# A change to a kernel

A Trainium2 kernel in raw Bass. Each change is traced through the code before it is run; then its result is given, and at the end why.

## The inputs

From the reference program:

~~~python
kernel_name = 'mk_prb_d2_jaxref_r4_9a1ab1'
~~~

The reference program's inputs, by name, type and shape:

~~~text
L0_attn_x: float32 [4, 1024, 256]
L0_attn_Wq: float32 [256, 256]
L0_attn_Wk: float32 [256, 256]
L0_attn_Wv: float32 [256, 256]
L0_ffn_Wr: float32 [256, 8]
L0_ffn_br: float32 [8]
L0_ffn_W1: float32 [8, 256, 1024]
L0_ffn_b1: float32 [8, 1024]
L0_ffn_W2: float32 [8, 1024, 256]
L0_ffn_b2: float32 [8, 256]
L1_attn_W_qkv: float32 [256, 768]
L1_attn_W_out: float32 [256, 256]
L1_ffn_W_r: float32 [256, 256]
L1_ffn_W_k: float32 [256, 256]
L1_ffn_W_v: float32 [256, 256]
L1_ffn_mu_r: float32 [256]
L1_ffn_mu_k: float32 [256]
~~~

## The kernel

This version passes the check below. Parts that the changes do not touch are left out, as marked.

~~~python
from contextlib import ExitStack
import concourse.bass as bass
from concourse import mybir
F32 = mybir.dt.float32
F32R = mybir.dt.float32r
F16 = mybir.dt.float16
BF16 = mybir.dt.bfloat16
I32 = mybir.dt.int32
U32 = mybir.dt.uint32
ALU = mybir.AluOpType
ACT = mybir.ActivationFunctionType
X = mybir.AxisListType.X
ds = bass.ds
P = 128
# ... lines 15 to 21 left out
        self.B, self.T, self.D = x.shape
        self.E, _, self.H = W1.shape
        self.N = self.B * self.T
        self.DC = self.D // P
# ... lines 26 to 44 left out
    def sb(name, shape, dt=F32):
        return ctx.enter_context(nc.sbuf_tensor(name, shape, dt))
    s.x_acc = sb("x_acc", [P, s.NT * s.D])
    s.ident = sb("ident", [P, P])
# ... lines 49 to 72 left out
    s.ps = ctx.enter_context(nc.psum_tensor("ps", [P, 8, 512], F32))
# ... lines 74 to 76 left out
def rows_of(a):
    first = 0
# ... lines 79 to 101 left out
def norm_route_attend(nc, s, x, Wq, Wk, Wv, Wr, br, b1, W1, W2, xn_rows):
    B, BT, NT, D, DC, E, K, T, MT = s.B, s.BT, s.NT, s.D, s.DC, s.E, s.K, s.T, s.MT
    ps = s.ps
    with ExitStack() as ctx:
        def sb(name, shape, dt=F32):
            return ctx.enter_context(nc.sbuf_tensor(name, shape, dt))
# ... lines 108 to 123 left out
        Q = 32
# ... lines 125 to 160 left out
        const_ready, numbers_ready = sem("const_ready"), sem("numbers_ready")
# ... lines 162 to 228 left out
        def _(pool):
            pool.memset(wr[:, :, :], 0.0).then_inc(padded, 1)
            pool.memset(brc[:, :], 0.0).then_inc(padded, 1)
            pool.memset(s.ident[:, :], 0.0).then_inc(const_ready, 1)
            pool.memset(ident_b[:, :], 0.0).then_inc(const_ready, 1)
            pool.memset(above[:, :], 0.0).then_inc(const_ready, 1)
            pool.memset(earlier[:, :], 1.0).then_inc(const_ready, 1)
            pool.memset(ones[:, :], 1.0).then_inc(const_ready, 1)
            pool.memset(s.eps[:, :], EPS).then_inc(const_ready, 1)
            pool.iota(tile_no[:, :], [[1, max(s.COUNTS)]], base=0, channel_multiplier=0,
                      allow_small_or_imprecise_dtypes=True).then_inc(const_ready, 1)
            pool.iota(rank8[:, :], [[-1, E]], base=E, channel_multiplier=0,
                      allow_small_or_imprecise_dtypes=True).then_inc(const_ready, 1)
            pool.wait_ge(const_ready, 8)
            for m in (s.ident, ident_b):
                pool.affine_select(out=m[:, :], in_=m[:, :], compare_op=ALU.not_equal, fill=1.0, base=0,
                                   pattern=[[-1, P]], channel_multiplier=1).then_inc(const_ready, 1)
            pool.affine_select(out=above[:, :], in_=above[:, :], compare_op=ALU.is_ge, fill=MASKED, base=0,
                               pattern=[[-1, P]], channel_multiplier=1).then_inc(const_ready, 1)
            pool.affine_select(out=earlier[:, :], in_=earlier[:, :], compare_op=ALU.is_gt, fill=0.0, base=0,
                               pattern=[[1, P]], channel_multiplier=-1).then_inc(const_ready, 1)
# ... lines 250 to 263 left out
        def _(pe):
            pe.wait_ge(const_ready, 12)
            pe.wait_ge(small_loaded, 16 * (2 + P // Q))
            pe.transpose(ps[:, 7, 0:E * s.HC], b1r[:, :], s.ident[0:E * s.HC, 0:E * s.HC]).then_inc(w_turned, 1)
            def turn_tokens(b):
                for q in range(4):
                    half, c = q // 2, q % 2
                    if c == 0:
                        pe.wait_ge(xn_ready, b + 1 + (half if b == 0 else 1))
# ... lines 273 to 326 left out
            def project(b, results):
                for n in results:
# ... lines 329 to 331 left out
                    if n < NZ:
                        m, half = n // 2, n % 2
# ... lines 334 to 422 left out
        def _(act):
            act.wait_ge(const_ready, 12)
# ... lines 425 to 436 left out
            def turned_out(b):
                for q in range(4):
                    act.wait_ge(turned, 4 * b + q + 1)
                    at = slice(q // 2 * 512, (q // 2 + 1) * 512)
                    act.activation(xnT(b, q % 2, at), ps[:, q, :], ACT.Copy).then_inc(xnT_ready, 1)
# ... lines 442 to 455 left out
            act.activation(s.b1T[:, :], ps[:, 7, 0:E * s.HC], ACT.Copy).then_inc(b1_ready, 1)
            act.wait_ge(small_loaded, 16 * (2 + P // Q))
# ... lines 458 to 463 left out
            act.activation(wh[:, :, :], w3[:, 2], ACT.Copy).then_inc(wh_ready, 1)
# ... lines 465 to 469 left out
            act.activation(xh[:, 0], xnT_early[:, :, 0:T], ACT.Copy).then_inc(xh_ready, 1)
# ... lines 471 to 495 left out
            def attend(b, first, last):
# ... lines 497 to 503 left out
                def turned_hi(a):
# ... lines 505 to 507 left out
                    act.activation(pTh[:, a % 2, 0:n, :].rearrange("p j q -> p (j q)"),
                                   ps[:, 4:6, :].rearrange("p h k -> p (h k)")[:, 0:n * P], ACT.Copy).then_inc(pT_hi, 1)
# ... lines 510 to 535 left out
        def _(dve):
            V = nc.vector
            dve.sem_inc(attended, 2)
            dve.wait_ge(const_ready, 12)
# ... lines 540 to 583 left out
            V.scalar_tensor_tensor(al[:, :, :], ps[:, 7, :].rearrange("p (c d) -> p c d", c=DC), D ** -0.5,
                                   ah[:, :, :].bitcast(F32), ALU.mult, ALU.subtract).then_inc(al_ready, 1)
# ... lines 586 to 627 left out
            V.tensor_tensor(R[6], R[3], R[4], ALU.add).then_inc(picked, 1)
# ... lines 629 to 722 left out
            def sum_tokens(group, bank):
# ... lines 724 to 726 left out
                else:
                    dve.wait_ge(table_added, group)
                    V.tensor_tensor(token_sums, token_sums, found_in(bank), ALU.add).then_inc(table_added, 1)
            def tokens_of_rows():
                dve.wait_ge(table_added, len(GROUPS))
                V.tensor_scalar(s.row_tokens[:, :], token_sums, float(MIDDLE), None, ALU.add).then_inc(tabled, 1)
            def tiles_of_experts():
                for n in range(3):
                    count, at = s.COUNTS[n], s.FIRST_TILE[n]
                    op = V.tensor_tensor(cmp[:, at:at + count, :],
                                         tile_no[:, 0:count].unsqueeze(2).to_broadcast([P, count, E - 1]),
                                         size_ends[:, n, 1:E].unsqueeze(1).to_broadcast([P, count, E - 1]), ALU.is_ge)
                then(op)
                then(V.tensor_reduce(cnt[:, :], cmp[:, :, :], X, ALU.add))
                V.tensor_copy(s.tile_expert[:, 0:MT], cnt[:, :]).then_inc(routed, 1)
            def attend(b, first, last):
                def row_max(a):
                    dve.wait_ge(score_mm, NS * b + a + 1)
                    for q, i, _ in rows_of(a):
                        op = V.tensor_reduce(neg_max[:, i:i + 1], score_columns(a, q, i), X, ALU.max, negate=True)
# ... lines 747 to 754 left out
                def add_attention(a):
# ... lines 756 to 762 left out
                    for q, i, _ in rows_of(a):
                        op = V.scalar_tensor_tensor(x_tile(b * BT + i), ps[:, 6 + a % 2, q * D:(q + 1) * D],
                                                    row_inv[:, i:i + 1], x_tile(b * BT + i), ALU.mult, ALU.add)
# ... lines 766 to 773 left out
                for a in range(NS):
                    if a + 1 < NS:
                        row_max(a + 1)
                    if first and a == 0:
                        rank()
                    if first and a == 1:
                        count_twos_and_ones()
                    if first and a == 2:
                        compare_ranks()
                    if first and a == 3:
                        place_tokens(0)
                        place_tokens(1)
                    if first and a == 4:
# ... lines 787 to 795 left out
                    if first and a == 0:
                        count_fours()
                    if first and a == 1:
                        place_experts()
                    if first and a == 2:
# ... lines 801 to 884 left out
def experts(nc, s, W1, W2, b1, b2, W_qkv, W_r, W_k, W_v, xn_rows, expert_out):
    D, DC, E, H, HC, MT = s.D, s.DC, s.E, s.H, s.HC, s.MT
    NQ = HC // 2
    ps = s.ps
    with ExitStack() as ctx:
        def sb(name, shape, dt=F32):
            return ctx.enter_context(nc.sbuf_tensor(name, shape, dt))
# ... lines 892 to 920 left out
        def y_rows(tile, first, n):
            return (s.rows[:, 1 - tile.parity, first:first + n] if tile.is_last()
                    else y[:, tile.parity, first:first + n, :])
        kh, kl = s.last_keys
        kh_ready, kl_ready = s.projecting[0:2]
        def key_half(n):
            return slice(n * 512, (n + 1) * 512)
        block = ctx.enter_context(nc.Block())
        @block.sync
        def _(sp):
            def load(tile):
                e = tile.expert(sp)
                if not tile.is_first():
                    if tile.lead is None:
                        sp.wait_ge(w1_lo, NQ * (tile.j - 1))
                        sp.wait_ge(w2_lo, NQ * (tile.j - 1))
# ... lines 937 to 980 left out
        def _(pe):
# ... lines 982 to 985 left out
            def turn_rows(tile):
                pe.wait_ge(s.rows_loaded[tile.parity], 16 * tile.parts_loaded)
                for c in range(DC):
                    for part in range(tile.parts):
                        mm = pe.transpose(turned_rows(tile)[:, c, part * P:(part + 1) * P],
                                          rows_part(s, tile, part)[:, c * P:(c + 1) * P], s.ident[:, :])
                mm.then_inc(rows_turned, 1)
            def up(tile, w):
                u = tile.parity
                for n in range(tile.chunks):
                    k = w * tile.chunks + n
                    if k % 2 == 0:
                        pe.wait_ge(w1_lo, NQ * tile.j + k // 2 + 1)
                    ws = slice(k * P, (k + 1) * P)
# ... lines 1000 to 1004 left out
            def down(tile, w):
# ... lines 1006 to 1009 left out
                for n in range(tile.chunks):
                    k = w * tile.chunks + n
                    if k % 2 == 0:
                        pe.wait_ge(w2_lo, NQ * tile.j + k // 2 + 1)
                    for part in range(tile.parts):
                        rs = slice(n * tile.size + part * P, n * tile.size + (part + 1) * P)
# ... lines 1016 to 1018 left out
            def up_rows(tile, half):
                u, cols = tile.parity, slice(half * 512, (half + 1) * 512)
                pe.wait_ge(w1_lo, NQ * tile.j + 2 * half + 2)
                for c in range(DC):
                    mm = three(ps[:, half, :], xTh[:, c, 0:P], xTl[:, c, 0:P], w1h[:, u, c, cols], w1l[:, u, c, cols],
                               c == 0, c == DC - 1)
                mm.then_inc(rows_up, 1)
            def turn_hidden(tile, half):
                pe.wait_ge(biased, 2 * tile.of_kind + half + 1)
                if half:
                    pe.wait_ge(h_lo, tile.unit)
                for n in range(4):
                    mm = pe.transpose(ps[:, 2 + half, n * P:(n + 1) * P], h32[:, half, n * P:(n + 1) * P], s.ident[:, :])
# ... lines 1032 to 1065 left out
        def _(act):
            def split(tile, q):
                cols = slice(q * H // NQ, (q + 1) * H // NQ)
# ... lines 1069 to 1071 left out
                act.activation(w1h[:, u, :, cols], w1raw[u][:, :, cols], ACT.Copy).then_inc(w1_hi, 1)
            def turned_hi(tile):
                act.wait_ge(rows_turned, tile.j + 1)
                act.activation(xTh[:, :, 0:tile.size], turned_rows(tile), ACT.Copy).then_inc(xT_hi, 1)
            first = ExpertTile(s, None, 0)
            split(first, 0)
            turned_hi(first)
            for q in range(1, NQ):
                split(first, q)
            def one_block(tile):
                later = tile.following()
                for q in range(NQ):
                    split(later, q)
                for half in range(2):
                    act.wait_ge(up_mm, tile.unit + half + 1)
                    act.activation(hh[:, half, :], ps[:, 2 + half, :], ACT.Relu).then_inc(h_hi, 1)
                turned_hi(later)
            def body(tile):
# ... lines 1090 to 1093 left out
                for w in range(tile.units):
# ... lines 1095 to 1098 left out
                    for n in range(tile.chunks):
                        cols = slice(n * tile.size, (n + 1) * tile.size)
# ... lines 1101 to 1104 left out
                    act.activation(hh[:, slot, 0:tile.width], h32[:, at, 0:tile.width], ACT.Copy).then_inc(h_hi, 1)
                    if tile.is_last():
                        if 1 <= w < 3:
                            act.activation(kh[:, :, key_half(w - 1)], s.xnT_last[:, :, key_half(w - 1)], ACT.Copy
# ... lines 1109 to 1122 left out
        def _(dve):
            V = nc.vector
            def split1(tile, q):
                dve.wait_ge(w1_hi, NQ * tile.j + q + 1)
                cols = slice(q * H // NQ, (q + 1) * H // NQ)
# ... lines 1128 to 1130 left out
            def split2(tile, q):
                ks = slice(2 * q, 2 * q + 2)
# ... lines 1133 to 1136 left out
                dve.wait_ge(w2_hi, NQ * tile.j + q + 1)
                V.tensor_tensor(w2l[:, u, ks], w2raw[u][:, ks], w2h[:, u, ks].bitcast(F32), ALU.subtract
                                ).then_inc(w2_lo, 1)
            def turned_lo(tile):
                dve.wait_ge(xT_hi, tile.j + 1)
                at = (slice(None), slice(None), slice(0, tile.size))
                V.tensor_tensor(xTl[at], turned_rows(tile), xTh[at].bitcast(F32), ALU.subtract).then_inc(xT_lo, 1)
            first = ExpertTile(s, None, 0)
            split1(first, 0)
            turned_lo(first)
            for q in range(1, NQ):
                split1(first, q)
            def add_bias(tile):
# ... lines 1150 to 1153 left out
                for half in range(0, tile.parts, 2):
                    n = min(tile.parts - half, 2)
                    bank = 7 if tile.kind == 2 else 4
                    op = V.tensor_tensor(y_rows(tile, half, n),
                                         ps[:, bank:bank + n, half // 2 * D:(half // 2 + 1) * D],
                                         b2row[:, tile.b2_slot, :].unsqueeze(1).to_broadcast([P, n, D]), ALU.add)
                op.then_inc(y_done, 1)
            def bias_rows(tile, half):
                dve.wait_ge(rows_up, 2 * tile.of_kind + half + 1)
                if half == 0:
                    dve.wait_ge(b1_loaded, 16 * tile.of_kind + 16)
                V.tensor_tensor(h32[:, half, :], ps[:, half, :], b1row[:, half * 512:(half + 1) * 512], ALU.add
                                ).then_inc(biased, 1)
            def one_block(tile):
# ... lines 1168 to 1173 left out
                for half in range(2):
                    dve.wait_ge(h_hi, tile.unit + half + 1)
                    V.scalar_tensor_tensor(hl[:, half, :], ps[:, 2 + half, :], 0.0, hh[:, half, :].bitcast(F32),
# ... lines 1177 to 1182 left out
            def body(tile):
# ... lines 1184 to 1188 left out
                for w in range(tile.units):
                    slot = w % 4
                    dve.wait_ge(h_hi, tile.unit + w + 1)
                    at = slice(0, tile.width)
# ... lines 1193 to 1221 left out
def combine_and_layer1(nc, s, expert_out, W_out, mu_r, mu_k, rope_cos, rope_sin, out):
    B, BT, D, DC, T, K = s.B, s.BT, s.D, s.DC, s.T, s.K
    HD = rope_cos.shape[1]
    HP = P // HD
    NG = BT // 2
    LOADS = 1 + 2 * DC + 2
    HB = T // 2
    ps = s.ps
    with ExitStack() as ctx:
        def sb(name, shape, dt=F32):
            return ctx.enter_context(nc.sbuf_tensor(name, shape, dt))
# ... lines 1233 to 1240 left out
        with ExitStack() as attention_only:
            def parts(name, shape):
                return [attention_only.enter_context(nc.sbuf_tensor(name + half, shape, F32R)) for half in "hl"]
# ... lines 1244 to 1250 left out
        oT, att = sb("oT", [P, DC, T]), sb("att", [P, BT, D])
        prob = qk[:, :, :, :].rearrange("p u j e -> p u (j e)")
        ah, al, wh, wl = (s.folded[:, n] for n in range(4))
        row_sum, row_inv, neg_max = sb("row_sum1", [P, BT]), sb("row_inv1", [P, BT]), sb("neg_max1", [P, BT])
        rot, straight = (s.shared[:, n, :].rearrange("p (u j d) -> p u j d", u=2, j=2) for n in range(2))
# ... lines 1256 to 1263 stand in the diff
        xh = sb("xh1", [P, DC, T], F32R)
        xl = s.folded[:, :, :, :].rearrange("p n c d -> p (n c d)").rearrange("p (c t) -> p c t", c=DC)
        wT = sb("wT", [P, 3, DC, D])
# ... lines 1267 to 1272 stand in the diff
        stats_done, mv_done, std_done, rstd_done, shift_done, xn_ready = (sem(n) for n in (
            "stats_done1", "mv_done1", "std_done1", "rstd_done1", "shift_done1", "xn_ready1"))
        turned, xnT_ready, mu_ready = sem("turned1"), sem("xnT_ready1"), sem("mu_ready")
        k_scaled, r_scaled, k_mixed, r_mixed = sem("k_scaled"), sem("r_scaled"), sem("k_mixed"), sem("r_mixed")
        qkv_mm, qkv_out, rotated, straight_done, summed, clipped, exp_done, feat_done = (sem(n) for n in (
            "qkv_mm", "qkv_out", "rotated", "straight_done", "summed", "clipped", "exp_done1", "feat_done"))
        k_mm, k_out, squared, r_mm, gate_ready = (sem(n) for n in ("k_mm", "k_out", "squared", "r_mm", "gate_ready"))
        qT_mm, qT_ready, kv_mm, kv_ready, v_mm, gated = (sem(n) for n in (
            "qT_mm", "qT_ready", "kv_mm", "kv_ready", "v_mm", "gated"))
        nd_mm, den_step, att_ready, att_turned, oT_ready = (sem(n) for n in (
            "nd_mm", "den_step", "att_ready", "att_turned", "oT_ready"))
# ... lines 1284 to 1290 left out
        def pair_of_tiles(bank):
            return bank.rearrange("p (j d) -> p j d", j=2)
# ... lines 1293 to 1299 left out
        def turns(b, u):
            i, size, count = units(b)[u]
            return [(c, 2 * u + c, slice(0, size * P), slice(i * P, (i + size) * P), 2 * (count - 1) + c + 1)
# ... lines 1303 to 1341 left out
        def _(pool):
            def gather_beside(b):
                beside = [(qkv_mm, NG * b + n + 1) for n in range(NG)]
                beside += [(k_mm, 4 * b + 1), (k_mm, 4 * b + 3), (r_mm, NG * b + 1), (r_mm, NG * b + 3)]
                for start, size, count in units(b):
                    pool.wait_ge(combined, count)
                    for i in range(start, start + size):
                        product, count = beside[i]
                        pool.wait_ge(product, count)
# ... lines 1351 to 1361 left out
            pool.memset(same_head[:, :], 1.0).then_inc(const_ready, 1)
            pool.memset(xnT[:, :, 0:1], 0.0).then_inc(const_ready, 1)
            pool.memset(v1[:, :, :, :, Q:Q + 1], 1.0).then_inc(const_ready, 1)
            heads = same_head[:, :].rearrange("p (h f) -> p h f", f=HD)
            pool.wait_ge(const_ready, 3)
            pool.affine_select(out=heads, in_=heads, compare_op=ALU.is_ge, fill=0.0, base=0,
                               pattern=[[-HD, HP], [0, HD]], channel_multiplier=1).then_inc(const_ready, 1)
# ... lines 1369 to 1376 stand in the diff
                for n in range(NG):
                    if b == B - 1:
                        pool.wait_ge(gated, NG * b + n + 1)
                        pool.tensor_tensor(x_tile(b * BT + 2 * n, 2), x_tile(b * BT + 2 * n, 2),
                                           gate[:, 2 * n:2 * n + 2, :].rearrange("p j d -> p (j d)"), ALU.add
                                           ).then_inc(gate_added, 1)
                        continue
                    pool.wait_ge(out_added, NG * b + n + 1 + NG)
                    pool.tensor_tensor(x_tile(b * BT + 2 * n, 2), x_tile(b * BT + 2 * n, 2),
                                       gate[:, 2 * n:2 * n + 2, :].rearrange("p j d -> p (j d)"), ALU.add
# ... lines 1387 to 1393 left out
        def _(pe):
            pe.wait_ge(s.later_loaded, 16 * 4)
            for n in range(3):
                for c in range(DC):
                    for d in range(DC):
                        mm = pe.transpose(ps[:, 4 + n, c * D + d * P:c * D + (d + 1) * P],
                                          s.wraw[:, n, d, c * P:(c + 1) * P], s.ident[:, :])
            mm.then_inc(weights_turned, 1)
            def turn(b, u):
                i, size, count = units(b)[u]
                hold(pe, xn_ready, count, passed)
                for c, bank, cols, _, _ in turns(b, u):
                    for k in range(size):
                        mm = pe.transpose(ps[:, bank, cols.start + k * P:cols.start + (k + 1) * P],
                                          xn[:, i + k, c * P:(c + 1) * P], s.ident[:, :])
                    mm.then_inc(turned, 1)
            def product(dst, lhsT, rhs):
                pe.matmul(dst, lhsT(0), rhs(0), start=True, stop=False)
                return pe.matmul(dst, lhsT(1), rhs(1), start=False, stop=True)
# ... lines 1413 to 1418 left out
            def tile_of(i):
                return slice(i * P, (i + 1) * P)
            def half_of(h):
                return slice(h * HB, (h + 1) * HB)
# ... lines 1423 to 1426 left out
            def project(results):
                for n in results:
# ... lines 1429 to 1431 left out
                    if n < NZ:
                        m, half = n // 2, n % 2
                        pe.wait_ge(kl_ready, LAST + half + 1)
                        at = slice(half * 512, (half + 1) * 512)
                        for c in range(DC):
                            mm = three(bank, ah[:, c, tile_of(m)], al[:, c, tile_of(m)], kh[:, c, at], kl[:, c, at],
                                       c == 0, c == DC - 1)
                    else:
                        for j in range(2):
                            at = tile_of(2 * (n - NZ) + j)
# ... lines 1442 to 1445 left out
            def scores(a):
                if a < 2:
                    pe.wait_ge(proj_lo, PROJECTED + NZ + 1 + 2 * a)
                for q, i, _ in rows_of(a):
                    L = (i + 1) * P
                    for h in range((L + 511) // 512):
                        w = min(512, L - 512 * h)
                        bank, ks = ps[:, 2 * (a % 2) + q + h, 0:w], slice(512 * h, 512 * h + w)
                        for c in range(DC):
                            three(bank, zh[:, c, tile_of(i)], zl[:, c, tile_of(i)], kh[:, c, ks], kl[:, c, ks],
# ... lines 1456 to 1459 left out
            def turn_rows(a):
# ... lines 1461 to 1465 left out
                for q, i, first_block in rows_of(a):
                    for j in range(i + 1):
                        n = first_block + j
                        mm = pe.transpose(ps[:, 4 + n // 4, (n % 4) * P:(n % 4 + 1) * P],
                                          prob[:, a % 2, 512 * q + j * P:512 * q + (j + 1) * P], s.ident[:, :])
# ... lines 1471 to 1499 left out
            def body(b, first, last):
                pe.wait_ge(out_added, NG * b + NG - 1)
                for n in range(NG):
                    if first and n < 2:
# ... lines 1504 to 1510 left out
                    for j in range(2):
                        i = 2 * n + j
                        ah, al = (lambda c: xh[:, c, tile_of(i)]), (lambda c: xl[:, c, tile_of(i)])
# ... lines 1514 to 1520 left out
                for n in range(4):
# ... lines 1522 to 1524 left out
                    product(ps[:, n, :], lambda c: wT[:, 1, c, tile_of(m)], lambda c: xkT[:, c, half_of(h)]
# ... lines 1526 to 1528 left out
                for n in range(NG):
                    for j in range(2):
                        mm = product(ps[:, 4 + n, j * D:(j + 1) * D], lambda c: xrT[:, c, tile_of(2 * n + j)],
                                     lambda c: wT[:, 0, c, :])
                    mm.then_inc(r_mm, 1)
                for n in range(4):
# ... lines 1535 to 1538 left out
                    for i in range(4):
                        mm = pe.transpose(ps[:, n, tile_of(i)], feat[:, 4 * h + i, tile_of(c)], s.ident[:, :])
                    mm.then_inc(qT_mm, 1)
                pe.wait_ge(gate_ready, NG * b + 2)
                for c in range(DC):
                    for i in range(BT):
                        for q in range(NQ):
                            of = slice(D + c * P + q * Q, D + c * P + (q + 1) * Q)
                            mm = pe.matmul(ps[q * Q:(q + 1) * Q, 4 + c, 0:Q + 1], feat[:, i, of], v1[:, i, c, q, :],
                                           start=(i == 0), stop=(i == BT - 1))
# ... lines 1549 to 1576 stand in the diff
                    for n in (2 * h, 2 * h + 1):
                        for j in range(2):
                            mm = product(ps[:, 4 + n, j * D:(j + 1) * D], lambda c: oT[:, c, tile_of(2 * n + j)],
                                         lambda c: wout[:, c, :])
                        mm.then_inc(out_mm, 1)
                pe.wait_ge(squared, 4 * b + 4)
                pe.wait_ge(gate_ready, NG * b + NG)
# ... lines 1584 to 1594 stand in the diff
                    turn(b + 1, 0)
                project_out(1)
                if not last:
                    turn(b + 1, 1)
            attend_last()
            pe.wait_ge(loaded, 16 * LOADS)
            sequences(pe, body)
        @block.scalar
        def _(act):
            def deviation(b, u):
                i, size, count = units(b)[u]
                act.wait_ge(mv_done, count)
                at = slice(i, i + size)
# ... lines 1608 to 1615 left out
            def turned_out(b, u):
                for c, bank, cols, tokens, count in turns(b, u):
                    act.wait_ge(turned, count)
                    at = slice(1 + tokens.start, 1 + tokens.stop)
                    act.activation(xnT[:, c, at], ps[:, bank, cols], ACT.Copy).then_inc(xnT_ready, 1)
                    act.wait_ge(xnT_ready, count)
                    act.activation(xh[:, c, tokens], xnT[:, c, at], ACT.Copy).then_inc(xh_ready, 1)
# ... lines 1623 to 1628 left out
            def project_hi(results):
                for n in results:
                    act.wait_ge(proj_mm, PROJECTED + n + 1)
                    if n < NZ:
                        act.activation(z_half(zh, n), ps[:, bank_of(n), :], ACT.Copy).then_inc(proj_hi, 1)
                    else:
                        act.activation(v_pair(vh, n), pair_of_tiles(ps[:, bank_of(n), :]), ACT.Copy
# ... lines 1636 to 1642 left out
            def turned_hi(a):
                act.wait_ge(prob_turned, ATTENDED + a + 1)
                act.wait_ge(attended, ATTENDED + a + 1)
                act.activation(pTh[:, a % 2, 0:blocks_of(a), :].rearrange("p j q -> p (j q)"), turned_columns(a), ACT.Copy
                               ).then_inc(pT_hi, 1)
            act.wait_ge(weights_turned, 1)
            act.activation(wT[:, 0:2].rearrange("p n c d -> p n (c d)"), ps[:, 4:6, :], ACT.Copy)
            act.activation(wT[:, 2].rearrange("p c d -> p (c d)"), ps[:, 6, :], ACT.Copy, scale=0.5
# ... lines 1651 to 1653 left out
            act.activation(wqkvh[:, :, :], s.wqkv, ACT.Copy).then_inc(wh_ready, 1)
# ... lines 1655 to 1669 left out
            act.wait_ge(const_ready, 3)
# ... lines 1671 to 1674 left out
            def body(b, first, last):
                def features(n):
                    two = feat[:, 2 * n:2 * n + 2, :]
                    act.wait_ge(summed, NG * b + n + 1 + 2)
                    act.activation(two, straight[:, n % 2], ACT.Relu, scale=-1.0).then_inc(clipped, 1)
                    act.wait_ge(clipped, NG * b + n + 1)
                    act.activation(two, two, ACT.Exp, scale=-1.0).then_inc(exp_done, 1)
                if not first:
                    act.wait_ge(nd_mm, NG * b)
                scaled(b)
                for n in range(NG):
                    act.wait_ge(qkv_mm, NG * b + n + 1)
                    act.wait_ge(summed, NG * b + n + 1)
                    for j in range(2):
                        bank = ps[:, (4 + 3 * n + j) % 8, :]
                        act.activation(qk[:, n % 2, j, 0:D], bank[:, 0:D], ACT.Copy, scale=HD ** -0.5)
                        act.activation(qk[:, n % 2, j, D:2 * D], bank[:, D:2 * D], ACT.Copy)
                    act.activation(v1[:, 2 * n:2 * n + 2].rearrange("p j c q f -> p (j c q) f")[:, :, 0:Q],
                                   ps[:, (6 + 3 * n) % 8, :].rearrange("p (g f) -> p g f", f=Q), ACT.Copy
# ... lines 1694 to 1696 left out
                def relu(n):
                    act.wait_ge(k_mm, 4 * b + n + 1)
                    m, h = n // 2, n % 2
                    at = act_k[:, m, h * HB:(h + 1) * HB]
                    act.activation(at, ps[:, n, :], ACT.Relu).then_inc(k_out, 1)
                def square(n):
                    act.wait_ge(k_out, 4 * b + n + 1)
                    m, h = n // 2, n % 2
                    at = act_k[:, m, h * HB:(h + 1) * HB]
# ... lines 1706 to 1710 left out
                if not first:
                    act.wait_ge(final, NG * b)
                for n in range(NG):
                    act.wait_ge(r_mm, NG * b + n + 1)
                    act.activation(gate[:, 2 * n:2 * n + 2, :], pair_of_tiles(ps[:, 4 + n, :]), ACT.Tanh, scale=0.5
# ... lines 1716 to 1718 left out
                for n in range(4):
                    act.wait_ge(qT_mm, 4 * b + n + 1)
                    h, c = n // 2, n % 2
                    act.activation(qT[:, c, h * HB:(h + 1) * HB], ps[:, n, :], ACT.Copy).then_inc(qT_ready, 1)
                if not last:
                    deviation(b + 1, 0)
                    normalized(b + 1, 0)
                for m in range(4):
                    h, c = m // 2, m % 2
# ... lines 1728 to 1734 stand in the diff
                    act.wait_ge(r_mixed, b + 1)
                    turned_out(b + 1, 0)
                    turned_out(b + 1, 1)
            sequences(act, body)
        @block.vector
        def _(dve):
# ... lines 1741 to 1748 left out
            def add_rows(b, u, k):
                start, size, count = units(b)[u]
                for i in range(start, start + size):
# ... lines 1752 to 1754 left out
                    op = V.scalar_tensor_tensor(x_tile(t), s.picked_rows[:, i, k, :], s.gates[:, ds(K * t + k, 1)],
                                                x_tile(t), ALU.mult, ALU.add)
# ... lines 1757 to 1775 left out
            def scales(b, u):
                i, size, count = units(b)[u]
                at = slice(i, i + size)
# ... lines 1779 to 1781 left out
                V.scalar_tensor_tensor(shift[:, at], mv[:, at, 0], -1.0, rstd[:, at], ALU.mult, ALU.mult
                                       ).then_inc(shift_done, 1)
            def project_lo(results):
                for n in results:
# ... lines 1786 to 1789 left out
                    else:
                        V.tensor_tensor(v_pair(vl, n), pair_of_tiles(ps[:, bank_of(n), :]), v_pair(vh, n).bitcast(F32),
                                        ALU.subtract).then_inc(proj_lo, 1)
            def row_max(a):
                dve.wait_ge(score_mm, ATTENDED + a + 1)
                for q, i, _ in rows_of(a):
                    op = V.tensor_reduce(neg_max[:, i:i + 1], score_columns(a, q, i), X, ALU.max, negate=True)
# ... lines 1797 to 1803 left out
            def add_attention(a):
# ... lines 1805 to 1809 left out
                for q, i, _ in rows_of(a):
                    op = V.scalar_tensor_tensor(x_tile(LAST * BT + i), ps[:, 6 + a % 2, q * D:(q + 1) * D],
                                                row_inv[:, i:i + 1], x_tile(LAST * BT + i), ALU.mult, ALU.add)
# ... lines 1813 to 1842 left out
            def body(b, first, last):
                def mix(dst, m, scaled, done):
                    dve.wait_ge(scaled, b + 1)
                    for c in range(DC):
                        op = V.scalar_tensor_tensor(dst[:, c, :], xnT[:, c, 0:T], rest_of_mu[:, m, c:c + 1],
                                                    dst[:, c, :], ALU.mult, ALU.add)
                    op.then_inc(done, 1)
                def turn_by_position(n):
# ... lines 1851 to 1854 left out
                    V.tensor_tensor(a.rearrange("p j (h f) -> p j h f", f=HD),
                                    qk[:, n % 2].rearrange("p j (h f) -> p j h f", f=HD),
                                    cos[:, 2 * n:2 * n + 2, :].unsqueeze(2).to_broadcast([P, 2, 2 * D // HD, HD]),
                                    ALU.mult).then_inc(straight_done, 1)
                    src = qk[:, n % 2].rearrange("p j (h f) -> p j h f", f=HD)
                    dst = rot[:, n % 2].rearrange("p j (h f) -> p j h f", f=HD)
                    for half in range(2):
                        to = slice(half * HD // 2, (half + 1) * HD // 2)
                        fro = slice((1 - half) * HD // 2, (2 - half) * HD // 2)
                        table = sin[:, 2 * n:2 * n + 2, to].unsqueeze(2).to_broadcast([P, 2, 2 * D // HD, HD // 2])
                        op = V.tensor_tensor(dst[:, :, :, to], src[:, :, :, fro], table, ALU.mult)
# ... lines 1866 to 1868 left out
                    V.tensor_tensor(a, a, rot[:, n % 2], ALU.add).then_inc(summed, 1)
                def feature(n):
                    dve.wait_ge(exp_done, NG * b + n + 1)
                    two = feat[:, 2 * n:2 * n + 2, :]
                    V.scalar_tensor_tensor(two, straight[:, n % 2], 0.0, two, ALU.max, ALU.add).then_inc(feat_done, 1)
                mix(xkT, 1, k_scaled, k_mixed)
                mix(xrT, 0, r_scaled, r_mixed)
                turn_by_position(0)
                for n in range(1, NG):
                    turn_by_position(n)
                    feature(n - 1)
                feature(NG - 1)
# ... lines 1881 to 1911 stand in the diff
                apply_gate(0)
                apply_gate(1)
                divide(0)
                divide(1)
                apply_gate(2)
# ... lines 1917 to 1923 left out
                for n in range(NG):
# ... lines 1925 to 1928 left out
                        dve.wait_ge(gate_added, n + 1)
                    V.tensor_tensor(x_tile(b * BT + 2 * n, 2), x_tile(b * BT + 2 * n, 2), ps[:, 4 + n, :], ALU.add
                                    ).then_inc(last_final if last else out_added, 1)
                if not last:
                    turned_lo(b + 1, 1)
# ... lines 1934 to 1939 stand in the diff
    s = Shapes(t["L0_attn_x"], t["L0_ffn_W1"])
    xn_rows = nc.dram_tensor("xn_rows", [s.N, s.D], F32, kind="Internal").ap()
    expert_out = nc.dram_tensor("expert_out", [s.ROWS, s.D], F32, kind="Internal").ap()
    with ExitStack() as ctx:
        s.ctx = ctx
# ... lines 1945 to 1972 left out
def kernel(**inputs):
# ... lines 1974 to 1977 left out
    _, T, D = inputs["L0_attn_x"].shape
# ... lines 1979 to 1988 left out
~~~

## The check

Each version is built for the chip and then run in the instruction-level simulator with its race detector on. The run must end, and the outputs must be finite and agree with the reference within bounds. A version can fail by a data race, a semaphore race, a deadlock, NaN or inf, wrong values, a read of memory that it has not written, or a refusal by the build. The simulator fills memory that was never written with NaN and refuses most reads of bytes that still belong to an earlier tile.

## Change 1, to the kernel above

~~~diff
--- before.py
+++ after.py
@@ -1256,8 +1256,9 @@
         Q, NQ = 32, P // 32
         v1 = sb("v1", [P, BT, DC, NQ, Q + 1])
         qT = xkT
-        kv = sb("kv", [P, DC, P + HP])
-        same_head, head_of = sb("same_head", [P, P]), sb("head_of", [P, HP])
+        HQ = Q // HD
+        kv = sb("kv", [P, DC, Q + HQ])
+        same_head, same_in_strip = sb("same_head", [P, P]), sb("same_in_strip", [P, Q])
         picked = sb("picked", [P, BT, K], U32)
         wout = sb("wout", [P, DC, D])
         wqkvh, wqkvl = sb("wqkvh", [P, DC, 3 * D], F32R), sb("wqkvl", [P, DC, 3 * D], F32R)
@@ -1267,6 +1268,15 @@
         mu, rest_of_mu = sb("mu", [P, 2, DC]), sb("rest_of_mu", [P, 2, DC])
         cos, sin = sb("cos", [P, BT, HD]), sb("sin", [P, BT, HD])
         den = sb("den", [P, 2, 2, DC, HP])
+        def quotient_columns(i, c, q):
+            at = ((i % 4) * DC + c) * (Q + HQ)
+            return ps[:, 4 * (1 - i // 4) + q, at:at + Q + HQ]
+        def quotients_of(n):
+            first = 4 * (1 - n // 2)
+            at = n % 2 * 2 * DC * (Q + HQ)
+            return ps[:, first:first + NQ, at:at + 2 * DC * (Q + HQ)].rearrange("p q (m f) -> p m q f", f=Q + HQ)
+        def turned_bank(h, c):
+            return (6 if h == 0 else 2) + c
         loaded, const_ready, weights_turned, weights_ready, passed = (sem(n) for n in (
             "loaded", "const_ready1", "weights_turned", "weights_ready", "passed1"))
         first_added, combined = sem("first_added"), sem("combined")
@@ -1369,8 +1379,6 @@
             pool.wait_ge(const_ready, 4)
             pool.affine_select(out=heads, in_=heads, compare_op=ALU.is_gt, fill=0.0, base=HD,
                                pattern=[[HD, HP], [0, HD]], channel_multiplier=-1).then_inc(const_ready, 1)
-            pool.wait_ge(const_ready, 5)
-            pool.tensor_copy(head_of[:, :], heads[:, :, 0]).then_inc(const_ready, 1)
             for i in range(1, BT):
                 gather_from_copy(i)
             def finish(b):
@@ -1549,28 +1557,29 @@
                 mm.then_inc(kv_mm, 1)
                 def mix_values(pairs):
                     for n in pairs:
-                        if n == 2:
-                            pe.wait_ge(qT_ready, 4 * b + 2)
+                        pe.wait_ge(qT_ready, 4 * b + n + 1)
                         for j in range(2):
-                            mm = product(ps[:, (6 + n) % 8, j * D:(j + 1) * D],
+                            mm = product(ps[:, n, j * D:(j + 1) * D],
                                          lambda c: act_k[:, c, tile_of(2 * n + j)], lambda c: wT[:, 2, c, :])
                         mm.then_inc(v_mm, 1)
-                def quotients(pairs):
-                    for n in pairs:
-                        if n >= 2:
-                            pe.wait_ge(gated, NG * b + 2 * (n - 1))
-                        for i in (2 * n, 2 * n + 1):
-                            for c in range(DC):
-                                mm = pe.matmul(ps[:, (2 + i) % 8, c * (P + HP):(c + 1) * (P + HP)],
-                                               qT[:, c, tile_of(i)], kv[:, c, :], start=True, stop=True)
-                        mm.then_inc(nd_mm, 1)
+                def quotients(half):
+                    if half:
+                        pe.wait_ge(gated, NG * b + NG)
+                    for i in range(4 * half, 4 * half + 4):
+                        for c in range(DC):
+                            for q in range(NQ):
+                                of = slice(q * Q, (q + 1) * Q)
+                                mm = pe.matmul(quotient_columns(i, c, q), qT[of, c, tile_of(i)], kv[of, c, :],
+                                               start=True, stop=True)
+                    mm.then_inc(nd_mm, 1)
                 def turn_attention(h):
                     pe.wait_ge(att_ready, NG * b + 2 * (h + 1))
                     if h:
                         pe.wait_ge(oT_ready, 4 * b + 2)
                     for c in range(DC):
                         for i in range(4):
-                            mm = pe.transpose(ps[:, 2 + c, tile_of(i)], att[:, 4 * h + i, tile_of(c)], s.ident[:, :])
+                            mm = pe.transpose(ps[:, turned_bank(h, c), tile_of(i)], att[:, 4 * h + i, tile_of(c)],
+                                              s.ident[:, :])
                         mm.then_inc(att_turned, 1)
                 def project_out(h):
                     pe.wait_ge(oT_ready, 4 * b + 2 * (h + 1))
@@ -1584,11 +1593,10 @@
                 mix_values(range(3))
                 pe.wait_ge(qT_ready, 4 * b + 4)
                 pe.wait_ge(kv_ready, b + 1)
-                quotients([0, 1])
+                quotients(0)
                 mix_values([3])
-                quotients([2])
                 turn_attention(0)
-                quotients([3])
+                quotients(1)
                 project_out(0)
                 turn_attention(1)
                 if not last:
@@ -1728,7 +1736,7 @@
                     if m == 2 and not last:
                         deviation(b + 1, 1)
                     act.wait_ge(att_turned, 4 * b + m + 1)
-                    act.activation(oT[:, c, h * HB:(h + 1) * HB], ps[:, 2 + c, :], ACT.Copy).then_inc(oT_ready, 1)
+                    act.activation(oT[:, c, h * HB:(h + 1) * HB], ps[:, turned_bank(h, c), :], ACT.Copy).then_inc(oT_ready, 1)
                     if m == 3 and not last:
                         normalized(b + 1, 1)
                 if not last:
@@ -1881,31 +1889,33 @@
                 def apply_gate(n):
                     dve.wait_ge(v_mm, NG * b + n + 1)
                     at = gate[:, 2 * n:2 * n + 2, :]
-                    V.scalar_tensor_tensor(at, at, 1.0, pair_of_tiles(ps[:, (6 + n) % 8, :]), ALU.add, ALU.mult
+                    V.scalar_tensor_tensor(at, at, 1.0, pair_of_tiles(ps[:, n, :]), ALU.add, ALU.mult
                                            ).then_inc(gated, 1)
                 def divide(n):
-                    dve.wait_ge(nd_mm, NG * b + n + 1)
-                    two = slice((2 + 2 * n) % 8, (2 + 2 * n) % 8 + 2)
-                    nd = ps[:, two, 0:DC * (P + HP)].rearrange("p j (c f) -> p j c f", c=DC)
-                    V.tensor_scalar(den[:, n % 2], nd[:, :, :, P:P + HP], 1e-6, None, ALU.max).then_inc(den_step, 1)
+                    dve.wait_ge(nd_mm, 2 * b + n // 2 + 1)
+                    nd = quotients_of(n)
+                    V.tensor_scalar(den[:, n % 2].rearrange("p j c (q h) -> p (j c) q h", h=HQ), nd[:, :, :, Q:Q + HQ], 1e-6, None,
+                                    ALU.max).then_inc(den_step, 1)
                     dve.wait_ge(den_step, 2 * (NG * b + n) + 1)
                     V.reciprocal(den[:, n % 2], den[:, n % 2]).then_inc(den_step, 1)
                     dve.wait_ge(den_step, 2 * (NG * b + n) + 2)
                     for j in range(2):
-                        op = V.tensor_tensor(att[:, 2 * n + j, :].rearrange("p (c h f) -> p c h f", c=DC, f=HD),
-                                             nd[:, j, :, 0:P].rearrange("p c (h f) -> p c h f", f=HD),
-                                             den[:, n % 2, j].unsqueeze(3).to_broadcast([P, DC, HP, HD]), ALU.mult)
+                        for c in range(DC):
+                            at = slice(c * P, (c + 1) * P)
+                            op = V.tensor_tensor(att[:, 2 * n + j, at].rearrange("p (q h f) -> p q h f", q=NQ, f=HD),
+                                                 nd[:, j * DC + c, :, 0:Q].rearrange("p q (h f) -> p q h f", f=HD),
+                                                 den[:, n % 2, j, c].rearrange("p (q h) -> p q h", h=HQ).unsqueeze(3)
+                                                 .to_broadcast([P, NQ, HQ, HD]), ALU.mult)
                     op.then_inc(att_ready, 1)
                 if not last:
                     combine(b + 1, 0)
                     add_rows(b + 1, 1, 0)
                 dve.wait_ge(kv_mm, b + 1)
-                for c in range(DC):
-                    V.tensor_tensor(kv[:, c, 0:P].rearrange("p (q f) -> p q f", f=Q),
-                                    ps[:, 4 + c, 0:Q].unsqueeze(1).to_broadcast([P, NQ, Q]),
-                                    same_head[:, :].rearrange("p (q f) -> p q f", f=Q), ALU.mult)
-                    op = V.tensor_scalar(kv[:, c, P:P + HP], head_of[:, :], ps[:, 4 + c, Q:Q + 1], None, ALU.mult)
-                op.then_inc(kv_ready, 1)
+                V.tensor_tensor(kv[:, :, 0:Q], ps[:, 4:4 + DC, 0:Q],
+                                same_in_strip[:, :].unsqueeze(1).to_broadcast([P, DC, Q]), ALU.mult)
+                V.tensor_tensor(kv[:, :, Q:], ps[:, 4:4 + DC, Q:Q + 1].to_broadcast([P, DC, HQ]),
+                                same_in_strip[:, 0:Q:HD].unsqueeze(1).to_broadcast([P, DC, HQ]), ALU.mult
+                                ).then_inc(kv_ready, 1)
                 if not last:
                     add_rows(b + 1, 1, 1)
                     scales(b + 1, 0)
@@ -1934,6 +1944,9 @@
             dve.wait_ge(loaded, 16 * LOADS)
             V.tensor_scalar(rest_of_mu[:, :, :], mu[:, :, :], -1.0, 1.0, ALU.mult, ALU.add).then_inc(mu_ready, 1)
             dve.wait_ge(mu_ready, 1)
+            dve.wait_ge(const_ready, 5)
+            V.tensor_reduce(same_in_strip[:, :], same_head[:, :].rearrange("p (q f) -> p f q", f=Q), X, ALU.add
+                            ).then_inc(const_ready, 1)
             dve.wait_ge(const_ready, 6)
             sequences(dve, body)
 def build(nc, t, out):
~~~

### Trace

1. Hunks in order.
 - Declarations: `kv` becomes `[P, DC, Q + HQ]`; `head_of` is replaced by `same_in_strip` `[P, Q]`. `HQ = Q // HD`.
 - Helpers: `quotient_columns`, `quotients_of`, `turned_bank` set PSUM banks.
 - Pool: the copy into `head_of` and its `const_ready` increment go.
 - PE: `mix_values` writes bank `n`; `quotients(half)` uses 32-row strips and increments `nd_mm` once per call; `turn_attention` uses banks 6, 7 and then 2, 3.
 - PE order: `quotients(0)`, `mix_values([3])`, `turn_attention(0)`, `quotients(1)`.
 - ACT: `oT` is read from `turned_bank(h, c)`.
 - DVE: `apply_gate` reads bank `n`; `divide` waits on `nd_mm` at `2 * b + n // 2 + 1`; `kv` is built by two ops.
 - DVE prologue: a reduction makes `same_in_strip` and increments `const_ready`.

2. Does `const_ready` still reach 6? The pool gives three memsets (3), the first select (4) and the second (5). DVE does `dve.wait_ge(const_ready, 5)`, reduces `same_head` over q, increments to 6, then waits for 6. The reduced bytes are written before that wait ends, and `kv` reads them only later in the same stream. Each row of the sum over q keeps the ones of its own head inside its strip, because a head lies within one strip. `same_in_strip[:, 0:Q:HD]` has HQ columns, as the output needs. No printed line reads `head_of` any more. This is sound.

3. Do the new columns fit and agree? With DC = 2, the tile in slot 3 with c = 1 starts at 7 * (Q + HQ). Even for HQ = 2 that ends at 8 * 34 = 272, below 512. For n = 1, `quotients_of` starts at 2 * DC * (Q + HQ), which is slot 2, where tile 2 was written; j and c give m = j * DC + c. For n = 3 the banks are 0 to 3, as tiles 6 and 7 use. Writer and reader agree.

4. Do row tiles collide in a bank? Strip q of `qT[of, ...]` and `kv[of, ...]` is row tile 32q, and its output goes to bank 4 * (1 - i // 4) + q. Each row tile has its own bank, so the Trainium skill's rule in its PSUM page that different row tiles may not access one bank together is met. Each product is a single start/stop matmul, so clearing bits over a bank does not lose data.

5. Are the banks free when PE writes them?
 - `mix_values` n = 0 waits for `qT_ready` 4b + 1, which is ACT's read of bank 0; n = 3 waits for 4b + 4. These close.
 - `quotients(0)` writes 4 to 7. Tanh reads of those banks are covered by `pe.wait_ge(gate_ready, NG * b + NG)`, and DVE's reads of banks 4 and 5 by `kv_ready`.
 - `turn_attention(0)` writes 6 and 7 after `att_ready` NG * b + 2, when divides 0 and 1 are done.
 - `quotients(1)` writes 0 to 3 after `gated` NG * b + 4.
 - `project_out(0)` writes 4 and 5, last read by those divides; `turn_attention(1)` writes 2 and 3 after `att_ready` NG * b + 4; `project_out(1)` writes 6 and 7 after `oT_ready` 4b + 4.
 - `turn(b + 1, 0)` uses banks 0 and 1, whose quotients were read before `att_ready` NG * b + 4.
 No unordered pair shows.

6. Can `quotients(1)` and DVE lock in b = 0? It needs `gated` 4, so `apply_gate(3)` must come before `divide(2)` in DVE order. The printed order stops at `apply_gate(2)`; the next lines are left out, so this point is not decided here.

7. Operands of the new DVE ops: `kv` takes PSUM banks 4 and 5 as one input and SBUF as the other; `divide` likewise has one PSUM input. Outputs lie in SBUF. GpSimd gets no PSUM operand.

8. Which waits count `nd_mm`? Its old increment stood inside `for n in pairs`, over calls `[0, 1]`, `[2]`, `[3]`: four per sequence. The new `mm.then_inc(nd_mm, 1)` stands after the loop over i, so it fires once per call: two per sequence. `divide` was rescaled: for b = 0, n = 0 to 3 it waits for 1, 1, 2, 2; for b = 1 for 3, 3, 4, 4.

9. Is every reader rescaled? ACT's `body` still has `if not first:` followed by `act.wait_ge(nd_mm, NG * b)`, outside the diff. Four pairs are used (`apply_gate`, `mix_values([3])`, eight tiles), so NG = 4. After b = 0 the semaphore stands at 2. At b = 1 ACT waits for 4.

10. Can PE at b = 1 supply the missing two without ACT? Its third increment is in `quotients(0)`, behind `pe.wait_ge(qT_ready, 4 * b + 4)`, thus 8. `qT_ready` is raised by ACT activations later in the same `body`, behind the stuck wait. Even before that, `scaled(b)` and ACT's evacuation of `qkv_mm` lie behind it; `mix` on DVE waits for `scaled`. So `nd_mm` stays at 2, ACT waits, and PE and DVE wait on ACT. The cycle is closed.

11. Could only one sequence exist, or could the semaphore be cleared? The body of `sequences` is left out, but its callers carry b, `first` and `last`, and code for `b + 1` when not last. Every printed wait grows with b (`4 * b`, `NG * b`), which fits several sequences and a count that is never cleared.

12. Weighing: the layout, masks, banks and PE waits hold on the printed lines. The fault certain on every schedule is the stale threshold on ACT: b = 1 demands 4 where b = 0 gave 2. The first sequence should go through, subject to step 6, which would also be a hang; then ACT stops for ever at the start of the second. The forecast is a deadlock.

Verdict before the run: it deadlocks (chance of passing: 3 in 100).

### Result

The version deadlocked.

~~~text
DeadlockException: Deadlock detected!
simulate(): machine quiescent with 44 timeline(s) still parked — deadlock:
  core 0 I-6461: parked on SemWait { wait: SyncWait { sync_type: semaphore, id: 247, ant_name: Some("final"), wait_mode: sem_ge_imm, wait_value: Some(8), wait_reg: None }, receive_overhead_ns: 0 }
  core 0 I-6631: parked on SemWait { wait: SyncWait { sync_type: semaphore, id: 217, ant_name: Some("qkv_mm"), wait_mode: sem_ge_imm, wait_value: Some(7), wait_reg: None }, receive_overhead_ns: 8 }
  core 0 I-7562: parked on SemWait { wait: SyncWait { sync_type: semaphore, id: 218, ant_name: Some("qkv_out"), wait_mode: sem_ge_reg, wait_value: None, wait_reg: Some("PE_tmp_7559") }, receive_overhead_ns: 29 }
~~~

## Trying a fix

Step 9 found it: ACT's stale `nd_mm` threshold, 4 against 2. ACT's own line is not among the three shown of 44. `qkv_mm` at 7 fits the pool's `gather_beside` in b = 1; the `qkv_out` wait, register `PE_tmp_7559`, is PE awaiting ACT.

~~~diff
--- before.py
+++ after.py
@@ -1689,5 +1689,5 @@
                     act.activation(two, two, ACT.Exp, scale=-1.0).then_inc(exp_done, 1)
                 if not first:
-                    act.wait_ge(nd_mm, NG * b)
+                    act.wait_ge(nd_mm, 2 * b)
                 scaled(b)
                 for n in range(NG):
~~~

Two increments per sequence make `2 * b` mean that all quotients of earlier sequences have finished, so ACT may reuse `qT`, which is `xkT`. Increments of the current sequence come only after this wait, through the projection chain. The `qkv_mm` wait for 7 suggests that b = 0 got through, which answers step 6. The remaining risk is a bank race between sequences or a left-out reader of an old count; the printed waits order the banks, so passing is likely. Chance of passing: 87 in 100.

The patched version passed the check.

The run confirms that the rescaled wait ends the deadlock and that no second fault shows in the simulator; the patched version was not run on a chip. The patch cures the fault: ACT still waits for every earlier quotient, as before the change, and no overlap or part of the change is given up. That the `qkv_out` wait is PE awaiting ACT, and that a projection chain orders the current increments, rests partly on left-out lines.

## Why change 1 failed

The deciding rule comes from the code: a threshold must count the increments that exist. Before the change the increment fell once per pair of tiles, four per sequence, so `NG * b` was exactly the total of the earlier sequences. A chip would hang too; the Trainium skill's page on hangs names unsatisfiable semaphore waits as a cause.

The trace in hindsight. The forecast was right. Step 9 decided it, with the recount of step 8 and the closed cycle of step 10; these hold. One supporting sentence in step 11 overstates: not every printed wait grows with b, since `dve.wait_ge(gate_added, n + 1)` in DVE's `body` does not. The forecast does not rest on it.

Step 6 left open whether `apply_gate(3)` precedes `divide(2)`, because the lines were left out. The patched version leaves those lines alone and runs to the end in the simulator, which the other order would not allow, so the doubt is settled and there is no second hang.

Step 11 inferred several sequences without seeing `sequences`. The register-held wait and the `qkv_mm` count, which lies beyond what one sequence asks for, bear that out and fit the NG = 4 of step 9.

To carry over. When a change alters how many times a loop increments a semaphore, recount every wait on that semaphore on every engine, including guards under `if not first:` outside the diff, for the first sequence and for later ones.
